# A change to a kernel

A Trainium2 kernel in Tile. Each change is traced through the code before it is run; then its result is given, and at the end why.

## The inputs

From the reference program:

~~~python
kernel_name = 'mk_adaln_d1_jaxref_r2_28e614'
~~~

The reference program's inputs, by name, type and shape:

~~~text
L0_attn_u: float32 [4, 1024, 2048]
L0_attn_Lambda_ri: float32 [64, 2]
L0_attn_p_ri: float32 [64, 2]
L0_attn_q_ri: float32 [64, 2]
L0_attn_Vc_ri: float32 [64, 64, 2]
L0_attn_Ct_ri: float32 [1, 64, 2]
L0_attn_Bp: float32 [64, 1]
L0_attn_D: float32 [1]
L0_attn_log_step: float32 [1]
L0_ffn_W: float32 [2048, 2048]
L0_ffn_bias: float32 [2048]
L0_ffn_A: float32 [16, 16, 2048]
L0_ffn_Bf: float32 [16, 2048, 16]
L0_ffn_coeffs: float32 [16]
L0_ffn_scales: float32 [16]
L0_c: float32 [4, 2048]
L0_wmod: float32 [2048, 12288]
~~~

## The kernel

This version passes the check below.

~~~python
from contextlib import ExitStack
import numpy as np
import concourse.bass as bass
import concourse.tile as tile
from concourse import mybir, bass_isa
from concourse.bass import ds
from concourse.masks import make_identity
from concourse._compat import with_exitstack
F32 = mybir.dt.float32
F16 = mybir.dt.float16
I32 = mybir.dt.int32
AF = mybir.ActivationFunctionType
ALU = mybir.AluOpType
AX = mybir.AxisListType
MUL, ADD, SUB = ALU.mult, ALU.add, ALU.subtract
PSUM = bass.MemoryType.PSUM
DRAM = bass.MemoryType.DRAM
RED = bass_isa.ReduceOp
P = 128
D = 2048
NB = 4
NC = D // P
HC = NC // 2
NU = 16
LNMAX = 46.0
FP_TOP = 4096.0
class Net:
    def __init__(self, ctx, tc, io):
        self.ctx, self.tc, self.nc, self.io = ctx, tc, tc.nc, io
        self.cst = ctx.enter_context(tc.tile_pool(name="cst", bufs=1))
        self.dram = ctx.enter_context(tc.tile_pool(name="scr", bufs=1, space=DRAM))
        self.acc = ctx.enter_context(tc.tile_pool(name="acc", bufs=5, space=PSUM))
        self.tps = ctx.enter_context(tc.tile_pool(name="tps", bufs=2, space=PSUM))
        self.mps = ctx.enter_context(tc.tile_pool(name="mps", bufs=1, space=PSUM))
    def const(self, name, shape, dt=F32):
        return self.cst.tile(shape, dt, tag=name, name=name)
    def pow2(self, pool, m, n, name, top=FP_TOP):
        v = self.nc.vector
        s = pool.tile([P, n], F32, tag=name + "_s", name=name + "_s")
        inv = pool.tile([P, n], F32, tag=name + "_i", name=name + "_i")
        v.tensor_scalar(inv, m, 1e-30, None, ALU.max)
        v.tensor_scalar(inv.bitcast(I32), inv.bitcast(I32), 0x7F800000, None, ALU.bitwise_and)
        v.tensor_scalar(inv, inv, 1.0 / top, None, MUL)
        v.reciprocal(s, inv)
        return s, inv
    def allmax(self, pool, m, n, name):
        r = pool.tile([P, n], F32, tag=name + "_r", name=name + "_r")
        self.nc.gpsimd.partition_all_reduce(r, m, P, RED.absmax)
        return r
    def rstd(self, pool, var, out, n, name):
        v = self.nc.vector
        ve = pool.tile([P, n], F32, tag=name + "_v", name=name + "_v")
        t = pool.tile([P, n], F32, tag=name + "_t", name=name + "_t")
        v.tensor_scalar(ve, var, 1e-5, None, ADD)
        self.nc.scalar.activation(t, ve, AF.Sqrt)
        v.reciprocal(out, t)
        v.tensor_tensor(t, out, out, MUL)
        v.tensor_tensor(t, t, ve, MUL)
        v.tensor_scalar(t, t, -0.5, 1.5, MUL, ADD)
        v.tensor_tensor(out, out, t, MUL)
    def s4(self, pool):
        nc, io = self.nc, self.io
        v = nc.vector
        tt, tsc, stt = v.tensor_tensor, v.tensor_scalar, v.scalar_tensor_tensor
        def T(shape, name, dt=F32):
            return pool.tile(shape, dt, tag=name, name=name)
        vec = T([P, 4, 2], "s4vec")
        vc = T([P, 64, 2], "s4vc")
        for h in range(2):
            hp = slice(64 * h, 64 * h + 64)
            nc.scalar.dma_start(out=vec[hp, 0, :], in_=io["Lambda_ri"])
            nc.scalar.dma_start(out=vec[hp, 1, :], in_=io["p_ri"])
            nc.scalar.dma_start(out=vec[hp, 2, :], in_=io["q_ri"])
            nc.scalar.dma_start(out=vec[hp, 3, :], in_=io["Ct_ri"].rearrange("o n c -> (o n) c"))
            nc.scalar.dma_start(out=vc[hp], in_=io["Vc_ri"])
        bp = T([P, 64], "s4bp")
        nc.sync.dma_start(out=bp, in_=io["Bp"].rearrange("m o -> (m o)").partition_broadcast(P))
        ls = T([P, 1], "s4ls")
        nc.sync.dma_start(out=ls, in_=io["log_step"].partition_broadcast(P))
        cs = T([P, 2, D], "s4cs")
        nc.sync.dma_start(out=cs, in_=io["t_cs"].partition_broadcast(P))
        csk = T([P, 2, 16], "s4csk")
        nc.sync.dma_start(out=csk, in_=io["t_csk"])
        tw = T([P, 2, 16, 16], "s4tw")
        nc.sync.dma_start(out=tw, in_=io["t_tw"])
        dft = T([P, 2, P], "s4dft")
        nc.sync.dma_start(out=dft, in_=io["t_dft"])
        z = T([P, 4], "s4z")
        mag = 12582912.0
        tsc(z[:, 0:1], ls, -1.4426950408889634, mag, MUL, ADD)
        tsc(z[:, 0:1], z[:, 0:1], mag, None, SUB)
        stt(z[:, 1:2], z[:, 0:1], -0.693359375, ls, MUL, SUB)
        stt(z[:, 1:2], z[:, 0:1], 2.12194440e-4, z[:, 1:2], MUL, ADD)
        co = [1 / 5040, 1 / 720, 1 / 120, 1 / 24, 1 / 6, 0.5, 1.0, 1.0]
        tsc(z[:, 2:3], z[:, 1:2], co[0], co[1], MUL, ADD)
        for c in co[2:]:
            tsc(z[:, 2:3], z[:, 2:3], z[:, 1:2], c, MUL, ADD)
        tsc(z[:, 3:4], z[:, 0:1], 128.0, 8388608.0, ADD, MUL)
        zi = T([P, 1], "s4zi", I32)
        v.tensor_copy(zi, z[:, 3:4])
        ts2 = T([P, 1], "s4ts")
        tt(ts2, z[:, 2:3], zi.bitcast(F32), MUL)
        vb = T([P, 2, 64], "s4vb")
        bq = T([P, 2], "s4bq")
        for c in range(2):
            tt(vb[:, c, :], vc[:, :, c], bp, MUL)
        v.tensor_reduce(bq, vb, AX.X, ADD)
        coef = T([P, 8], "s4coef")
        t8 = T([P, 8], "s4t8")
        lo, hi = slice(0, 64), slice(64, 128)
        lam, pv, qv, ct = (vec[:, i, :] for i in range(4))
        for i, (x, y) in enumerate(((ct, bq), (ct, pv), (qv, bq), (qv, pv))):
            re, im = t8[:, 2 * i : 2 * i + 1], t8[:, 2 * i + 1 : 2 * i + 2]
            tt(re, x[:, 0:1], y[:, 0:1], MUL)
            stt(re, x[:, 1:2], y[:, 1:2], re, MUL, ADD)
            tt(im, x[:, 1:2], y[:, 0:1], MUL)
            stt(im, x[:, 0:1], y[:, 1:2], im, MUL, SUB)
        t8v = t8.rearrange("p (v c) -> p v c", c=2)
        cov = coef.rearrange("p (v c) -> p v c", c=2)
        v.tensor_copy(coef[lo], t8[lo])
        tsc(cov[hi, :, 0], t8v[hi, :, 1], -1.0, None, MUL)
        v.tensor_copy(cov[hi, :, 1], t8v[hi, :, 0])
        nl = T([P, 2], "s4nl")
        tsc(nl, lam, -1.0, None, MUL)
        fa = T([P, 2], "s4fa")
        v.tensor_copy(fa[lo, 0:1], nl[lo, 0:1])
        v.tensor_copy(fa[hi, 0:1], lam[hi, 1:2])
        v.memset(fa[lo, 1:2], 0.0)
        tsc(fa[hi, 1:2], ts2[hi], -1.0, None, MUL)
        rp = self.mps.tile([P, 16, 8], F32, tag="m", name="s4rp")
        w = 512
        for c0 in range(0, D, w):
            cc, sc = cs[:, 0, ds(c0, w)], cs[:, 1, ds(c0, w)]
            wi = pool.tile([P, w], F32, tag="s4wi", name="s4wi", bufs=2)
            wr = pool.tile([P, w], F32, tag="s4wr", name="s4wr", bufs=2)
            nu = pool.tile([P, w], F32, tag="s4nu", name="s4nu", bufs=2)
            tsc(wi, sc, ts2, None, MUL)
            stt(wi, cc, nl[:, 1:2], wi, MUL, ADD)
            nc.scalar.activation(wr, cc, AF.Square, scale=nl[:, 0:1])
            tsc(nu, sc, fa[:, 1:2], None, MUL)
            stt(nu, cc, fa[:, 0:1], nu, MUL, ADD)
            nc.scalar.activation(wi, wi, AF.Square)
            tt(wr, wr, wi, ADD)
            v.reciprocal(wr, wr)
            tt(nu, nu, wr, MUL)
            for c in range(w // P):
                g = c0 // P + c
                nc.tensor.matmul(
                    rp[:, g, :], nu[:, ds(P * c, P)], coef,
                    start=(g == 0), stop=(g == NC - 1), skip_group_check=True,
                )
        r = T([P, 8, 16], "s4R")
        v.tensor_copy(r.rearrange("p v k -> p k v"), rp)
        ck, sk = csk[:, 0, :], csk[:, 1, :]
        n16 = [0]
        def new():
            n16[0] += 1
            return T([P, 16], f"s4q{n16[0]}")
        def cmul(xr, xi, yr, yi, conj=False):
            zr, zm, t, u = new(), new(), new(), new()
            tt(zr, xr, yr, MUL)
            tt(t, xi, yi, MUL)
            tt(zr, zr, t, ADD if conj else SUB)
            tt(zm, xi, yr, MUL)
            tt(u, xr, yi, MUL)
            tt(zm, zm, u, SUB if conj else ADD)
            return zr, zm
        mr, mi = cmul(r[:, 2], r[:, 3], r[:, 4], r[:, 5])
        dr, di, d2, t = new(), new(), new(), new()
        tt(dr, ck, r[:, 6], MUL)
        tsc(dr, dr, 1.0, None, ADD)
        tt(di, ck, r[:, 7], MUL)
        tt(d2, dr, dr, MUL)
        tt(t, di, di, MUL)
        tt(d2, d2, t, ADD)
        v.reciprocal(d2, d2)
        tt(d2, d2, ck, MUL)
        qr, qi = cmul(mr, mi, dr, di, conj=True)
        tt(qr, qr, d2, MUL)
        tt(qi, qi, d2, MUL)
        tt(qr, r[:, 0], qr, SUB)
        tt(qi, r[:, 1], qi, SUB)
        ar, ai = cmul(ck, sk, qr, qi)
        def bc(x):
            return x.unsqueeze(1).to_broadcast([P, 16, 16])
        zz = T([P, 2, 16], "s4zz")
        w1, w2 = T([P, 16, 16], "s4w1"), T([P, 16, 16], "s4w2")
        for o, (x, y, op) in enumerate(((ar, ai, SUB), (ai, ar, ADD))):
            tt(w1, tw[:, 0], bc(x), MUL)
            tt(w2, tw[:, 1], bc(y), MUL)
            tt(w1, w1, w2, op)
            v.tensor_reduce(zz[:, o, :], w1, AX.X, ADD)
        kp = self.mps.tile([P, 16], F32, tag="m", name="s4kp")
        for c in range(2):
            nc.tensor.matmul(kp, dft[:, c, :], zz[:, c, :], start=(c == 0), stop=(c == 1))
        return kp
    def toeplitz(self, pool):
        nc, v = self.nc, self.nc.vector
        kk = pool.tile([P, 16], F32, tag="kk", name="kk")
        kp = self.s4(pool)
        v.tensor_copy(kk, kp)
        dt = pool.tile([1, 1], F32, tag="dt", name="dt")
        nc.sync.dma_start(out=dt, in_=self.io["D"].unsqueeze(0))
        v.tensor_tensor(kk[0:1, 0:1], kk[0:1, 0:1], dt, ADD)
        m = pool.tile([P, 1], F32, tag="km", name="km")
        v.tensor_reduce(m, kk, AX.X, ALU.max, apply_absolute_value=True)
        s, self.kinv = self.pow2(self.cst, self.allmax(pool, m, 1, "km"), 1, "ks")
        v.tensor_scalar(kk, kk, s, None, MUL)
        kd = self.dram.tile([P + D], F32, tag="kd", name="kd")
        z = pool.tile([1, P], F32, tag="kz", name="kz")
        v.memset(z, 0.0)
        nc.sync.dma_start(out=kd[0:P].unsqueeze(0), in_=z)
        nc.sync.dma_start(out=kd[P:].rearrange("(a b) -> a b", b=16), in_=kk)
        rows = self.dram.tile([P * (P + D)], F32, tag="kr", name="kr")
        nc.sync.dma_start(out=rows.rearrange("(s n) -> s n", s=P), in_=kd.partition_broadcast(P))
        kb = pool.tile([P, D], F32, tag="kb", name="kb")
        src = bass.AP(tensor=rows.tensor, offset=rows.offset + P, ap=[[P + D - 1, P], [1, D]])
        nc.sync.dma_start(out=kb, in_=src)
        kv = kb.rearrange("p (m e t) -> p m e t", e=2, t=P)
        ev, od = kv[:, :, 0, :], kv[:, :, 1, :]
        self.kf = []
        for f in range(3):
            hi = self.kpool.tile([P, HC * P], F16, tag=f"kh{f}", name=f"kh{f}")
            lo = self.kpool.tile([P, HC * P], F16, tag=f"kl{f}", name=f"kl{f}")
            h3, l3 = (x.rearrange("p (m t) -> p m t", t=P) for x in (hi, lo))
            if f == 0:
                src = ev
            else:
                src = pool.tile([P, HC, P], F32, tag="kdif", name="kdif")
                if f == 1:
                    v.tensor_scalar(src[:, 0:1], ev[:, 0:1], -1.0, None, MUL)
                    v.tensor_tensor(src[:, 1:], od[:, 0 : HC - 1], ev[:, 1:], SUB)
                else:
                    v.tensor_tensor(src, od, ev, SUB)
            v.tensor_copy(h3, src)
            v.tensor_tensor(l3, src, h3, SUB)
            self.kf.append((hi, lo))
    def prep_mod(self, pool):
        nc, v = self.nc, self.nc.vector
        c = pool.tile([P, NB, 16], F32, tag="mc", name="mc")
        nc.sync.dma_start(out=c, in_=self.io["c"].rearrange("b (p j) -> p b j", j=16))
        th = pool.tile([P, NB, 16], F32, tag="mth", name="mth")
        nc.scalar.activation(th, c, AF.Tanh, scale=0.5)
        v.tensor_scalar(th, th, 0.5, 0.5, MUL, ADD)
        v.tensor_tensor(th, th, c, MUL)
        self.sct = self.const("sct", [P, 16, 8, NB])
        v.tensor_copy(
            self.sct.rearrange("p j r b -> p r b j"),
            th.unsqueeze(1).to_broadcast([P, 8, NB, 16]),
        )
    def mod_begin(self):
        self.modps = self.mps.tile([P, 512], F32, tag="m", name="modps")
    def mod_load(self, pool, sec, j):
        w = pool.tile([P, D], F32, tag="wm", name="wm")
        src = self.io["wmod"].rearrange("(p j) n -> p j n", j=16)
        self.nc.sync.dma_start(out=w, in_=src[:, j, ds(sec * D, D)])
        return w
    def mod_mm(self, w, j):
        for g in range(4):
            self.nc.tensor.matmul(
                self.modps[32 * g : 32 * g + 32, :],
                self.sct[:, j].rearrange("p r b -> p (r b)"),
                w[:, ds(512 * g, 512)],
                start=(j == 0), stop=(j == 15), skip_group_check=True,
            )
    def mod_column(self, pool, name, plus_one):
        nc, v = self.nc, self.nc.vector
        row = pool.tile([P, 512], F32, tag="mg0", name="mrow")
        nc.scalar.copy(row, self.modps)
        ps = self.tps.tile([P, 4, P], F32, tag="t", name="mtp")
        for c in range(4):
            nc.tensor.transpose(ps[:, c, :], row[:, ds(P * c, P)], self.ident)
        col = self.const(name, [P, NC, NB])
        src = ps.rearrange("p c (q r) -> p q c r", r=32)[:, :, :, 0:NB]
        dst = col.rearrange("p (q c) b -> p q c b", c=4)
        v.tensor_scalar(dst, src, plus_one, None, ADD)
        return col
    def mod_gate(self, pool, name, bias=None):
        nc, v = self.nc, self.nc.vector
        g = pool.tile([P, 512], F32, tag="mg0", name="mg0")
        v.tensor_copy(g, self.modps)
        m = pool.tile([P, 512], F32, tag="mg1", name="mg1")
        nc.scalar.activation(m, g, AF.Abs)
        v.tensor_scalar(m, m, 0.25, None, ALU.max)
        v.tensor_scalar(g, g, 0.0, 2.0, ALU.is_ge, MUL)
        v.scalar_tensor_tensor(g, g, 1.0, m, SUB, MUL)
        outs = [g]
        if bias is not None:
            bt = pool.tile([P, 512], F32, tag="mg2", name="mg2")
            for q in range(4):
                nc.sync.dma_start(out=bt[32 * q : 32 * q + 32], in_=bias[ds(512 * q, 512)].partition_broadcast(32))
            v.tensor_tensor(bt, bt, g, MUL)
            outs.append(bt)
        res = []
        for i, t in enumerate(outs):
            dr = self.dram.tile([NB, D], F32, tag=f"{name}{i}", name=f"{name}{i}")
            for q in range(4):
                nc.sync.dma_start(out=dr[:, ds(512 * q, 512)], in_=t[32 * q : 32 * q + NB])
            res.append(dr)
        return res
    def fold_scale(self, pool, mul, add, name, winv=None):
        v = self.nc.vector
        if winv is not None:
            for t in (mul, add):
                v.tensor_tensor(t, t, winv.unsqueeze(2).to_broadcast([P, NC, NB]), MUL)
        b = pool.tile([P, 2, NB], F32, tag="fsb", name="fsb")
        for i, t in enumerate((mul, add)):
            v.tensor_reduce(b[:, i, :], t.rearrange("p c b -> p b c"), AX.X, ALU.max, apply_absolute_value=True)
        m = pool.tile([P, NB], F32, tag="fsm", name="fsm")
        v.scalar_tensor_tensor(m, b[:, 0, :], LNMAX, b[:, 1, :], MUL, ADD)
        s, inv = self.pow2(self.cst, self.allmax(pool, m, NB, name), NB, name)
        for t in (mul, add):
            v.tensor_tensor(t, t, s.unsqueeze(1).to_broadcast([P, NC, NB]), MUL)
        return inv
    def prep_lora(self, pool, tmp):
        nc, v, io = self.nc, self.nc.vector, self.io
        ws = pool.tile([P, 2, 2], F32, tag="lws", name="lws")
        for i, n in enumerate(("coeffs", "scales")):
            x = io[n]
            for k in range(2):
                src = bass.AP(tensor=x.tensor, offset=x.offset + 8 * k, ap=[[1, 8], [0, 16], [1, 1]])
                nc.sync.dma_start(out=ws[:, i, k : k + 1], in_=src)
        a = tmp.tile([P, 2, D], F32, tag="we", name="la")
        nc.sync.dma_start(out=a, in_=io["A"].rearrange("e r d -> (e r) d").rearrange("(k p) d -> p k d", p=P))
        am = pool.tile([P, 2], F32, tag="lam", name="lam")
        v.tensor_reduce(am, a, AX.X, ALU.max, apply_absolute_value=True)
        sa, ia = self.pow2(pool, am, 2, "lsa")
        wt = pool.tile([P, 2], F32, tag="lwt", name="lwt")
        v.tensor_tensor(wt, ws[:, 0, :], ws[:, 1, :], MUL)
        v.tensor_tensor(wt, wt, ia, MUL)
        self.lad = self.dram.tile([HC, P, 2, 2, 2, P], F16, tag="lad", name="lad")
        for k in range(2):
            v.tensor_scalar(a[:, k], a[:, k], sa[:, k : k + 1], None, MUL)
            for h in range(2):
                hl = tmp.tile([P, 2, 1024], F16, tag="wch", name="lah", bufs=2)
                ah = a[:, k, ds(1024 * h, 1024)]
                nc.scalar.copy(hl[:, 0], ah)
                v.tensor_tensor(hl[:, 1], ah, hl[:, 0], SUB)
                for x in range(2):
                    nc.sync.dma_start(
                        out=self.lad[:, :, k, x, h].rearrange("c p d -> p c d"),
                        in_=hl[:, x].rearrange("p (c d) -> p c d", d=P),
                    )
        b = tmp.tile([P, 2, D], F32, tag="we", name="lb")
        nc.sync.dma_start(out=b, in_=io["BfT"].rearrange("(k p) o -> p k o", p=P))
        for k in range(2):
            v.tensor_scalar(b[:, k], b[:, k], wt[:, k : k + 1], None, MUL)
        bm = pool.tile([P, 1], F32, tag="lbm", name="lbm")
        v.tensor_reduce(bm, b, AX.XY, ALU.max, apply_absolute_value=True)
        sb, self.linv = self.pow2(self.cst, self.allmax(pool, bm, 1, "lbm"), 1, "lsb")
        self.bh = pool.tile([P, 2, D], F16, tag="lbh", name="lbh")
        self.bl = pool.tile([P, 2, D], F16, tag="lbl", name="lbl")
        for k in range(2):
            v.tensor_scalar(b[:, k], b[:, k], sb, None, MUL)
            nc.scalar.copy(self.bh[:, k], b[:, k])
            v.tensor_tensor(self.bl[:, k], b[:, k], self.bh[:, k], SUB)
        self.winv = self.const("winv", [P, NC])
        self.wcd = self.dram.tile([2, 7, P, HC, 2, 512], F16, tag="wcd", name="wcd")
    def merge(self, pool, tmp, c):
        nc, v = self.nc, self.nc.vector
        la = tmp.tile([P, 2, 2, 2, P], F16, tag="lac", name="lac")
        nc.sync.dma_start(out=la, in_=self.lad[c])
        we = tmp.tile([P, 2, D], F32, tag="we", name="we")
        for h in range(2):
            nc.sync.dma_start(out=we[:, h], in_=self.io["WT"][ds(P * (c + HC * h), P), :])
        for h in range(2):
            for q in range(4):
                ps = self.acc.tile([P, 512], F32, tag="a", name="lps")
                osl = ds(512 * q, 512)
                n = 0
                for k in range(2):
                    for x, y in ((0, self.bh), (0, self.bl), (1, self.bh)):
                        nc.tensor.matmul(ps, la[:, k, x, h], y[:, k, osl], start=(n == 0), stop=(n == 5))
                        n += 1
                v.scalar_tensor_tensor(we[:, h, osl], ps, self.linv, we[:, h, osl], MUL, ADD)
                yield
        m = pool.tile([P, 1], F32, tag="wem", name="wem")
        v.tensor_reduce(m, we, AX.XY, ALU.max, apply_absolute_value=True)
        s, inv = self.pow2(pool, m, 1, "wes")
        for h in range(2):
            v.tensor_copy(self.winv[:, c + HC * h : c + HC * h + 1], inv)
            nc.scalar.activation(we[:, h], we[:, h], AF.Copy, scale=s)
        yield
        b11, b12 = we[:, 0, 0:1024], we[:, 0, 1024:2048]
        b21, b22 = we[:, 1, 0:1024], we[:, 1, 1024:2048]
        combos = ((b11, b22, ADD), (b11,), (b12, b22, SUB), (b21, b11, SUB), (b22,), (b11, b12, ADD), (b21, b22, ADD))
        for i, cb in enumerate(combos):
            if len(cb) == 1:
                t = cb[0]
            else:
                t = tmp.tile([P, 1024], F32, tag="wct", name="wct")
                nc.gpsimd.tensor_tensor(t, cb[0], cb[1], cb[2])
            hl = tmp.tile([P, 2, 2, 512], F16, tag="wch", name="wch", bufs=2)
            tv = t.rearrange("p (q n) -> p q n", n=512)
            nc.scalar.copy(hl[:, :, 0, :], tv)
            v.tensor_tensor(hl[:, :, 1, :], tv, hl[:, :, 0, :], SUB)
            nc.sync.dma_start(out=self.wcd[:, i, :, c].rearrange("q p h n -> p q h n"), in_=hl)
            yield
    def normalize(self, pl, x, tag):
        nc, v = self.nc, self.nc.vector
        st = pl["sm"].tile([P, 4, 6], F32, tag="st" + tag, name="st" + tag)
        for q in range(4):
            v.bn_stats(st[:, q], x[:, ds(512 * q, 512)])
        mv = pl["sm"].tile([P, 2], F32, tag="mv" + tag, name="mv" + tag)
        v.bn_aggr(mv, st)
        rs = pl["sm"].tile([P, 1], F32, tag="rs" + tag, name="rs" + tag)
        self.rstd(pl["sm"], mv[:, 1:2], rs, 1, "r" + tag)
        n = pl["n"].tile([P, D], F32, tag="n", name="n" + tag)
        v.tensor_scalar(n, x, mv[:, 0:1], rs, SUB, MUL)
        return n
    def conv_load(self, pl, r):
        x = pl["x"].tile([P, D], F32, tag="x", name="x")
        self.nc.sync.dma_start(out=x, in_=self.io["x"][ds(P * r, P), :])
        return x
    def conv_prep(self, pl, r, x):
        nc, v = self.nc, self.nc.vector
        b = r // 8
        n = self.normalize(pl, x, "1")
        hs = [[pl["h"].tile([P, HC, P], F16, tag=f"h{f}{x}", name=f"h{f}{x}") for x in range(2)] for f in range(3)]
        for c0 in range(0, NC, 4):
            tp = self.tps.tile([P, 4, P], F32, tag="t", name="tp")
            t = pl["t"].tile([P, 4, P], F32, tag="t", name="t")
            for k in range(4):
                c = c0 + k
                nc.tensor.transpose(tp[:, k], n[:, ds(P * c, P)], self.ident)
                nc.scalar.activation(
                    t[:, k], tp[:, k], AF.Identity,
                    bias=self.sa[:, c, b : b + 1], scale=self.ca[:, c, b : b + 1],
                )
            tv = t.rearrange("p (i e) n -> p i e n", e=2)
            sm = pl["t"].tile([P, 2, P], F32, tag="sm", name="sm")
            v.tensor_tensor(sm, tv[:, :, 0, :], tv[:, :, 1, :], ADD)
            for f, src in enumerate((sm, tv[:, :, 1, :], tv[:, :, 0, :])):
                hi, lo = (x[:, c0 // 2 : c0 // 2 + 2] for x in hs[f])
                nc.scalar.copy(hi, src)
                v.tensor_tensor(lo, src, hi, SUB)
        return hs
    def conv_mm(self, pl, hs):
        nc, v = self.nc, self.nc.vector
        y = pl["y"].tile([P, D], F32, tag="y", name="y")
        yv = y.rearrange("p (j e t) -> p j e t", e=2, t=P)
        for q in range(2):
            last = 4 * q + 3
            for f in range(3):
                ps = self.acc.tile([P, 4, P], F32, tag="a", name=f"y{f}")
                pf = ps.rearrange("p j t -> p (j t)")
                for i in range(last + 1):
                    o = P * max(0, i - 4 * q)
                    k0 = P * max(0, 4 * q - i)
                    n = 512 - o
                    n3 = 0
                    for x, z in ((0, 0), (0, 1), (1, 0)):
                        nc.tensor.matmul(
                            pf[:, o:512], hs[f][x][:, i], self.kf[f][z][:, ds(k0, n)],
                            start=(i == 0 and n3 == 0), stop=(i == last and n3 == 2),
                        )
                        n3 += 1
                if f == 0:
                    qs = pl["t"].tile([P, 4, P], F32, tag="qs", name="qs")
                    nc.scalar.copy(qs, ps)
                else:
                    v.tensor_tensor(yv[:, 4 * q : 4 * q + 4, f - 1, :], ps, qs, ADD)
        return y
    def conv_post(self, pl, r, x, y):
        nc, v = self.nc, self.nc.vector
        v.tensor_tensor(y, y, self.gat, MUL)
        v.tensor_tensor(y, y, x, ADD)
        nc.sync.dma_start(out=self.x1d[r], in_=y)
        n = self.normalize(pl, y, "2")
        for c0 in range(0, NC, 4):
            nt = pl["nt"].tile([P, 4, P], F32, tag="nt", name="nt")
            tp = self.tps.tile([P, 4, P], F32, tag="t", name="tp2")
            for k in range(4):
                nc.tensor.transpose(tp[:, k], n[:, ds(P * (c0 + k), P)], self.ident)
            nc.scalar.copy(nt, tp)
            nc.sync.dma_start(out=self.n2d[r // 2][:, c0 : c0 + 4, r % 2, :], in_=nt)
    def gate_tile(self, pool, dr, b, inv, tag, cols=None):
        t = pool.tile([P, D], F32, tag=tag, name=tag)
        self.nc.sync.dma_start(out=t, in_=dr[b].partition_broadcast(P))
        for s in inv:
            self.nc.vector.tensor_scalar(t, t, s, None, MUL)
        return t
    def left(self, pl, u):
        nc, v = self.nc, self.nc.vector
        b = u // 4
        t = pl["t"].tile([P, NC, 2, P], F32, tag="t", name="gt")
        for q in range(4):
            for h in range(2):
                sl = slice(HC * h + 2 * q, HC * h + 2 * q + 2)
                nc.sync.dma_start(out=t[:, sl], in_=self.n2d[u][:, sl])
                for c in range(sl.start, sl.stop):
                    nc.scalar.activation(
                        t[:, c], t[:, c], AF.Identity,
                        bias=self.sb[:, c, b : b + 1], scale=self.cb[:, c, b : b + 1],
                    )
        a11, a12 = t[:, 0:HC, 0, :], t[:, HC:NC, 0, :]
        a21, a22 = t[:, 0:HC, 1, :], t[:, HC:NC, 1, :]
        combos = {
            0: (a11, a22, ADD), 2: (a11,), 1: (a21, a22, ADD), 4: (a11, a12, ADD),
            3: (a22,), 6: (a12, a22, SUB), 5: (a21, a11, SUB),
        }
        res = {}
        for i, cb in combos.items():
            hl = pl["l"].tile([P, HC, 2, P], F16, tag="l", name="lf")
            if len(cb) == 1:
                s = cb[0]
            else:
                s = pl["s"].tile([P, HC, P], F32, tag="s", name="ls")
                v.tensor_tensor(s, cb[0], cb[1], cb[2])
            nc.scalar.copy(hl[:, :, 0, :], s)
            v.tensor_tensor(hl[:, :, 1, :], s, hl[:, :, 0, :], SUB)
            nc.sync.dma_start(out=self.lfd[u, i], in_=hl)
            res[i] = hl
        return res
    def left_load(self, pl, u, i):
        hl = pl["l"].tile([P, HC, 2, P], F16, tag="l", name="lf")
        self.nc.sync.dma_start(out=hl, in_=self.lfd[u, i])
        return hl
    def left_again(self, pl, u):
        return {i: self.left_load(pl, u, i) for i in ORDER}
    def ffn_unit(self, pl, u, q, lf, wc):
        nc, v = self.nc, self.nc.vector
        ps = {}
        def prod(i, name):
            first = name not in ps
            if first:
                ps[name] = self.acc.tile([P, 512], F32, tag="a", name="f" + name)
            n = 0
            for k in range(HC):
                for x, y in ((0, 0), (0, 1), (1, 0)):
                    nc.tensor.matmul(
                        ps[name], lf[i][:, k, x, :], wc[i][:, k, y, :],
                        start=(first and n == 0), stop=(n == 3 * HC - 1), skip_group_check=True,
                    )
                    n += 1
        def copy(name, tag):
            t = pl["e"].tile([P, 512], F32, tag=tag, name=tag)
            nc.scalar.copy(t, ps[name])
            return t
        xs = []
        for r in range(2):
            x = pl["o"].tile([P, 2, 512], F32, tag="o", name="xo")
            src = self.x1d[2 * u + r].rearrange("p (h n) -> p h n", h=2)[:, :, ds(512 * q, 512)]
            nc.sync.dma_start(out=x, in_=src)
            v.tensor_tensor(x, x, self.gbias, ADD)
            xs.append(x)
        def finish(r, h, cv):
            t = pl["e"].tile([P, 512], F32, tag="fin", name="fin")
            v.tensor_tensor(t, cv, self.gbt[:, h], MUL)
            v.tensor_tensor(xs[r][:, h], xs[r][:, h], t, ADD)
        prod(0, "X")
        s1 = copy("X", "s1")
        prod(2, "Y")
        s3 = copy("Y", "s3")
        prod(1, "Z")
        s2 = copy("Z", "s2")
        v.tensor_tensor(s3, s3, s2, SUB)
        v.tensor_tensor(s1, s1, s3, ADD)
        prod(4, "Y")
        c12 = copy("Y", "c12")
        finish(0, 1, c12)
        prod(3, "Z")
        c21 = copy("Z", "c21")
        finish(1, 0, c21)
        v.tensor_tensor(s3, s3, c12, SUB)
        v.tensor_tensor(s3, s3, c21, ADD)
        prod(6, "X")
        v.tensor_tensor(s3, s3, ps["X"], ADD)
        finish(0, 0, s3)
        prod(5, "V")
        v.tensor_tensor(s1, s1, ps["V"], ADD)
        finish(1, 1, s1)
        for r in range(2):
            dst = self.io["out"][ds(256 * u + P * r, P), :].rearrange("p (h n) -> p h n", h=2)[:, :, ds(512 * q, 512)]
            nc.sync.dma_start(out=dst, in_=xs[r])
ORDER = (0, 2, 1, 4, 3, 6, 5)
STEPS = 7
@with_exitstack
def net(ctx: ExitStack, tc: tile.TileContext, io):
    nc = tc.nc
    k = Net(ctx, tc, io)
    k.ident = k.const("ident", [P, P])
    make_identity(nc, k.ident)
    k.x1d = k.dram.tile([32, P, D], F32, tag="x1d", name="x1d")
    k.n2d = k.dram.tile([NU, P, NC, 2, P], F32, tag="n2d", name="n2d")
    k.lfd = k.dram.tile([NU, 7, P, HC, 2, P], F16, tag="lfd", name="lfd")
    with tc.tile_pool(name="wm", bufs=3) as wmp, tc.tile_pool(name="msm", bufs=1) as msm, \
            tc.tile_pool(name="kt", bufs=1) as k.kpool:
        k.prep_mod(msm)
        with tc.tile_pool(name="st", bufs=1) as stp:
            k.toeplitz(stp)
        def section(sec):
            for q in range(16):
                if q == 0:
                    k.mod_begin()
                k.mod_mm(k.mod_load(wmp, sec, q), q)
                yield
            if sec == 0:
                k.sa = k.mod_column(msm, "sa", 0.0)
                k.hinv = k.fold_scale(msm, k.ca, k.sa, "fs1")
            elif sec == 1:
                k.ca = k.mod_column(msm, "ca", 1.0)
            elif sec == 2:
                k.gad, = k.mod_gate(msm, "gad")
            elif sec == 4:
                k.cb = k.mod_column(msm, "cb", 1.0)
            elif sec == 3:
                k.sb = k.mod_column(msm, "sb", 0.0)
            else:
                k.gbd = k.mod_gate(msm, "gbd", io["bias"])
            yield
        for sec in (1, 0):
            for _ in section(sec):
                pass
        pools = {}
        with ExitStack() as p1:
            for name, bufs in (("lora", 1), ("mrg", 1), ("x", 4), ("n", 2), ("h", 2), ("t", 2), ("y", 2), ("sm", 4), ("g", 1), ("nt", 2)):
                pools[name] = p1.enter_context(tc.tile_pool(name="p1" + name, bufs=bufs, reuse_waits="tile"))
            pl = pools
            def rest():
                yield from section(2)
                k.prep_lora(pl["lora"], pl["mrg"])
                yield
                for c in range(HC):
                    yield from k.merge(pl["lora"], pl["mrg"], c)
                for sec in (4, 3, 5):
                    yield from section(sec)
                k.ginv = k.fold_scale(msm, k.cb, k.sb, "fs2", k.winv)
                yield
            fill = rest()
            xs, hs = {}, {}
            for r in range(2):
                xs[r] = k.conv_load(pl, r)
            hs[0] = k.conv_prep(pl, 0, xs[0])
            for _ in range(18):
                next(fill)
            for r in range(32):
                if r + 2 < 32:
                    xs[r + 2] = k.conv_load(pl, r + 2)
                if r + 1 < 32:
                    hs[r + 1] = k.conv_prep(pl, r + 1, xs[r + 1])
                b = r // 8
                if r % 8 == 0:
                    k.gat = k.gate_tile(pl["g"], k.gad, b, [k.hinv[:, b : b + 1], k.kinv], "gat")
                y = k.conv_mm(pl, hs.pop(r))
                k.conv_post(pl, r, xs.pop(r), y)
                for _ in range(STEPS):
                    next(fill, None)
            for _ in fill:
                pass
    with ExitStack() as p2:
        pl = {}
        for name, bufs in (("w", 1), ("t", 1), ("s", 1), ("l", 8), ("o", 3), ("e", 1), ("g", 1)):
            pl[name] = p2.enter_context(tc.tile_pool(name="p2" + name, bufs=bufs, reuse_waits="tile"))
        for q in range(2):
            lf, wc = {}, {}
            make = k.left if q == 0 else k.left_again
            if q == 0:
                lf[0] = make(pl, 0)
            else:
                lf[0] = {}
            for i in ORDER:
                w = pl["w"].tile([P, HC, 2, 512], F16, tag=f"w{i}", name=f"w{i}")
                nc.sync.dma_start(out=w, in_=k.wcd[q, i])
                wc[i] = w
                if q == 1:
                    lf[0][i] = k.left_load(pl, 0, i)
            for u in range(NU):
                b = u // 4
                if u % 4 == 0:
                    ts_ = []
                    for i in range(2):
                        t = pl["g"].tile([P, 2, 512], F32, tag=f"gb{i}", name=f"gb{i}")
                        src = k.gbd[i][b].rearrange("(h n) -> h n", h=2)[:, ds(512 * q, 512)]
                        nc.sync.dma_start(out=t, in_=src.partition_broadcast(P))
                        ts_.append(t)
                    k.gbt, k.gbias = ts_
                    nc.vector.tensor_scalar(k.gbt, k.gbt, k.ginv[:, b : b + 1], None, MUL)
                k.ffn_unit(pl, u, q, lf.pop(u), wc)
                if u + 1 < NU:
                    lf[u + 1] = make(pl, u + 1)
def tables():
    n = D
    kv = np.arange(n)
    cs = np.stack([np.cos(np.pi * kv / n), np.sin(np.pi * kv / n)]).astype(np.float32)
    k1 = np.arange(P)[:, None]
    kk = k1 + P * np.arange(16)[None]
    csk = np.stack([np.cos(np.pi * kk / n), np.sin(np.pi * kk / n)], 1).astype(np.float32)
    ph = 2 * np.pi * (kk[:, None, :] * np.arange(16)[None, :, None] % n) / n
    tw = np.stack([np.cos(ph), np.sin(ph)], 1).astype(np.float32)
    a = 2 * np.pi * ((k1 * np.arange(P)[None]) % P) / P
    dft = (np.stack([np.cos(a), -np.sin(a)], 1) / n).astype(np.float32)
    return dict(t_cs=cs, t_csk=csk, t_tw=tw, t_dft=dft)
def layout(inputs):
    g = {n.removeprefix("L0_attn_").removeprefix("L0_ffn_").removeprefix("L0_"): np.asarray(a) for n, a in inputs.items()}
    r = {n: g[n] for n in ("Lambda_ri", "p_ri", "q_ri", "Vc_ri", "Ct_ri", "Bp", "D", "log_step", "bias", "A", "coeffs", "scales", "c", "wmod")}
    r["x"] = g["u"].reshape(-1, D)
    r["WT"] = g["W"].T
    r["BfT"] = g["Bf"].transpose(0, 2, 1).reshape(-1, D)
    r.update(tables())
    return {n: np.ascontiguousarray(a) for n, a in r.items()}
def kernel(**inputs):
    import concourse.bacc as _bacc
    from concourse.bass_utils import run_bass_kernel_spmd as _run
    nc = _bacc.Bacc("TRN2", target_bir_lowering=False, num_devices=1)
    arrays, io = {}, {}
    for name, a in layout(inputs).items():
        arrays[f"in_{name}"] = a
        io[name] = nc.dram_tensor(f"in_{name}", a.shape, mybir.dt.from_np(a.dtype), kind="ExternalInput").ap()
    io["out"] = nc.dram_tensor("out_0", (NB * 1024, D), F32, kind="ExternalOutput").ap()
    with tile.TileContext(nc) as tc:
        net(tc, io)
    r = _run(nc, [arrays], core_ids=[0])
    return r.results[0]["out_0"].reshape(NB, 1024, D)
~~~

## The check

Each version is built for the chip and then run in the instruction-level simulator with its race detector on. The run must end, and the outputs must be finite and agree with the reference within bounds. A version can fail by a data race, a semaphore race, a deadlock, NaN or inf, wrong values, a read of memory that it has not written, or a refusal by the build. The simulator fills memory that was never written with NaN and refuses most reads of bytes that still belong to an earlier tile. Tile gives a tile its slot at its first write; tiles of one tag take their slots in the order in which the code first writes them, while other ready work may be reordered; a deadlock over slots is found when the kernel is built.

## Change 1, to the kernel above

~~~diff
--- before.py
+++ after.py
@@ -38,7 +38,7 @@
         v = self.nc.vector
         s = pool.tile([P, n], F32, tag=name + "_s", name=name + "_s")
         inv = pool.tile([P, n], F32, tag=name + "_i", name=name + "_i")
-        v.tensor_scalar(inv, m, 1e-30, None, ALU.max)
+        v.tensor_scalar(inv, m, 1e-18, None, ALU.max)
         v.tensor_scalar(inv.bitcast(I32), inv.bitcast(I32), 0x7F800000, None, ALU.bitwise_and)
         v.tensor_scalar(inv, inv, 1.0 / top, None, MUL)
         v.reciprocal(s, inv)
@@ -127,7 +127,7 @@
         v.tensor_copy(fa[hi, 0:1], lam[hi, 1:2])
         v.memset(fa[lo, 1:2], 0.0)
         tsc(fa[hi, 1:2], ts2[hi], -1.0, None, MUL)
-        rp = self.mps.tile([P, 16, 8], F32, tag="m", name="s4rp")
+        rp = self.tps.tile([P, 16, 8], F32, tag="t", name="s4rp")
         w = 512
         for c0 in range(0, D, w):
             cc, sc = cs[:, 0, ds(c0, w)], cs[:, 1, ds(c0, w)]
@@ -190,14 +190,18 @@
             tt(w2, tw[:, 1], bc(y), MUL)
             tt(w1, w1, w2, op)
             v.tensor_reduce(zz[:, o, :], w1, AX.X, ADD)
-        kp = self.mps.tile([P, 16], F32, tag="m", name="s4kp")
+        kp = self.tps.tile([P, 16], F32, tag="t", name="s4kp")
         for c in range(2):
             nc.tensor.matmul(kp, dft[:, c, :], zz[:, c, :], start=(c == 0), stop=(c == 1))
         return kp
-    def toeplitz(self, pool):
+    def toeplitz(self, pool, others):
         nc, v = self.nc, self.nc.vector
         kk = pool.tile([P, 16], F32, tag="kk", name="kk")
-        kp = self.s4(pool)
+        with self.tc.high_priority():
+            kp = self.s4(pool)
+        for o in others:
+            for _ in o:
+                pass
         v.tensor_copy(kk, kp)
         dt = pool.tile([1, 1], F32, tag="dt", name="dt")
         nc.sync.dma_start(out=dt, in_=self.io["D"].unsqueeze(0))
@@ -321,26 +325,15 @@
                 src = bass.AP(tensor=x.tensor, offset=x.offset + 8 * k, ap=[[1, 8], [0, 16], [1, 1]])
                 nc.sync.dma_start(out=ws[:, i, k : k + 1], in_=src)
         a = tmp.tile([P, 2, D], F32, tag="we", name="la")
-        nc.sync.dma_start(out=a, in_=io["A"].rearrange("e r d -> (e r) d").rearrange("(k p) d -> p k d", p=P))
+        nc.sync.dma_start(out=a, in_=io["A"].rearrange("c p k h d -> p c k (h d)"))
         am = pool.tile([P, 2], F32, tag="lam", name="lam")
-        v.tensor_reduce(am, a, AX.X, ALU.max, apply_absolute_value=True)
+        av = a.rearrange("p k d -> p (k d)").rearrange("p (c k d) -> p k c d", c=HC, k=2)
+        v.tensor_reduce(am, av, AX.XY, ALU.max, apply_absolute_value=True)
         sa, ia = self.pow2(pool, am, 2, "lsa")
         wt = pool.tile([P, 2], F32, tag="lwt", name="lwt")
         v.tensor_tensor(wt, ws[:, 0, :], ws[:, 1, :], MUL)
         v.tensor_tensor(wt, wt, ia, MUL)
-        self.lad = self.dram.tile([HC, P, 2, 2, 2, P], F16, tag="lad", name="lad")
-        for k in range(2):
-            v.tensor_scalar(a[:, k], a[:, k], sa[:, k : k + 1], None, MUL)
-            for h in range(2):
-                hl = tmp.tile([P, 2, 1024], F16, tag="wch", name="lah", bufs=2)
-                ah = a[:, k, ds(1024 * h, 1024)]
-                nc.scalar.copy(hl[:, 0], ah)
-                v.tensor_tensor(hl[:, 1], ah, hl[:, 0], SUB)
-                for x in range(2):
-                    nc.sync.dma_start(
-                        out=self.lad[:, :, k, x, h].rearrange("c p d -> p c d"),
-                        in_=hl[:, x].rearrange("p (c d) -> p c d", d=P),
-                    )
+        self.lsa = sa
         b = tmp.tile([P, 2, D], F32, tag="we", name="lb")
         nc.sync.dma_start(out=b, in_=io["BfT"].rearrange("(k p) o -> p k o", p=P))
         for k in range(2):
@@ -358,8 +351,13 @@
         self.wcd = self.dram.tile([2, 7, P, HC, 2, 512], F16, tag="wcd", name="wcd")
     def merge(self, pool, tmp, c):
         nc, v = self.nc, self.nc.vector
+        lf = tmp.tile([P, 2, 2, P], F32, tag="laf", name="laf")
+        nc.sync.dma_start(out=lf, in_=self.io["A"][c])
         la = tmp.tile([P, 2, 2, 2, P], F16, tag="lac", name="lac")
-        nc.sync.dma_start(out=la, in_=self.lad[c])
+        for k in range(2):
+            v.tensor_scalar(lf[:, k], lf[:, k], self.lsa[:, k : k + 1], None, MUL)
+        nc.scalar.copy(la[:, 0], lf)
+        v.tensor_tensor(la[:, 1], lf, la[:, 0], SUB)
         we = tmp.tile([P, 2, D], F32, tag="we", name="we")
         for h in range(2):
             nc.sync.dma_start(out=we[:, h], in_=self.io["WT"][ds(P * (c + HC * h), P), :])
@@ -370,32 +368,49 @@
                 n = 0
                 for k in range(2):
                     for x, y in ((0, self.bh), (0, self.bl), (1, self.bh)):
-                        nc.tensor.matmul(ps, la[:, k, x, h], y[:, k, osl], start=(n == 0), stop=(n == 5))
+                        nc.tensor.matmul(ps, la[:, x, k, h], y[:, k, osl], start=(n == 0), stop=(n == 5))
                         n += 1
                 v.scalar_tensor_tensor(we[:, h, osl], ps, self.linv, we[:, h, osl], MUL, ADD)
                 yield
-        m = pool.tile([P, 1], F32, tag="wem", name="wem")
-        v.tensor_reduce(m, we, AX.XY, ALU.max, apply_absolute_value=True)
-        s, inv = self.pow2(pool, m, 1, "wes")
+        m = pool.tile([P, 4], F32, tag="wem", name="wem")
+        for h in range(2):
+            for q in range(2):
+                j = tmp.tile([P, 1024], F32, tag="wct", name="wsq")
+                i = 2 * h + q
+                nc.scalar.activation(j, we[:, h, ds(1024 * q, 1024)], AF.Square, accum_out=m[:, i : i + 1])
+        mm = pool.tile([P, 1], F32, tag="wmm", name="wmm")
+        v.tensor_reduce(mm, m, AX.X, ADD)
+        nc.scalar.activation(mm, mm, AF.Sqrt)
+        s, inv = self.pow2(pool, mm, 1, "wes")
         for h in range(2):
             v.tensor_copy(self.winv[:, c + HC * h : c + HC * h + 1], inv)
             nc.scalar.activation(we[:, h], we[:, h], AF.Copy, scale=s)
         yield
         b11, b12 = we[:, 0, 0:1024], we[:, 0, 1024:2048]
         b21, b22 = we[:, 1, 0:1024], we[:, 1, 1024:2048]
-        combos = ((b11, b22, ADD), (b11,), (b12, b22, SUB), (b21, b11, SUB), (b22,), (b11, b12, ADD), (b21, b22, ADD))
-        for i, cb in enumerate(combos):
-            if len(cb) == 1:
-                t = cb[0]
-            else:
-                t = tmp.tile([P, 1024], F32, tag="wct", name="wct")
-                nc.gpsimd.tensor_tensor(t, cb[0], cb[1], cb[2])
+        def put(i, t):
             hl = tmp.tile([P, 2, 2, 512], F16, tag="wch", name="wch", bufs=2)
             tv = t.rearrange("p (q n) -> p q n", n=512)
             nc.scalar.copy(hl[:, :, 0, :], tv)
             v.tensor_tensor(hl[:, :, 1, :], tv, hl[:, :, 0, :], SUB)
             nc.sync.dma_start(out=self.wcd[:, i, :, c].rearrange("q p h n -> p q h n"), in_=hl)
-            yield
+        put(0, b11)
+        put(1, b21)
+        yield
+        put(2, b22)
+        t1 = tmp.tile([P, 1024], F32, tag="wct", name="wct")
+        v.tensor_tensor(t1, b12, b11, SUB)
+        put(4, t1)
+        yield
+        v.tensor_tensor(b12, b22, b12, SUB)
+        put(6, b12)
+        yield
+        v.tensor_tensor(b11, b12, b11, ADD)
+        put(5, b11)
+        yield
+        v.tensor_tensor(b21, b21, b11, SUB)
+        put(3, b21)
+        yield
     def normalize(self, pl, x, tag):
         nc, v = self.nc, self.nc.vector
         st = pl["sm"].tile([P, 4, 6], F32, tag="st" + tag, name="st" + tag)
@@ -406,7 +421,12 @@
         rs = pl["sm"].tile([P, 1], F32, tag="rs" + tag, name="rs" + tag)
         self.rstd(pl["sm"], mv[:, 1:2], rs, 1, "r" + tag)
         n = pl["n"].tile([P, D], F32, tag="n", name="n" + tag)
-        v.tensor_scalar(n, x, mv[:, 0:1], rs, SUB, MUL)
+        if tag in ACTNORM:
+            mb = pl["sm"].tile([P, 1], F32, tag="mb" + tag, name="mb" + tag)
+            v.scalar_tensor_tensor(mb, mv[:, 0:1], -1.0, rs, MUL, MUL)
+            nc.scalar.activation(n, x, AF.Identity, bias=mb, scale=rs)
+        else:
+            v.tensor_scalar(n, x, mv[:, 0:1], rs, SUB, MUL)
         return n
     def conv_load(self, pl, r):
         x = pl["x"].tile([P, D], F32, tag="x", name="x")
@@ -416,13 +436,15 @@
         nc, v = self.nc, self.nc.vector
         b = r // 8
         n = self.normalize(pl, x, "1")
-        hs = [[pl["h"].tile([P, HC, P], F16, tag=f"h{f}{x}", name=f"h{f}{x}") for x in range(2)] for f in range(3)]
+        hc = [pl["h"].tile([P, NC, P], F16, tag=f"hc{x}", name=f"hc{x}") for x in range(2)]
+        hs = [pl["h"].tile([P, HC, P], F16, tag=f"hs{x}", name=f"hs{x}") for x in range(2)]
         for c0 in range(0, NC, 4):
             tp = self.tps.tile([P, 4, P], F32, tag="t", name="tp")
             t = pl["t"].tile([P, 4, P], F32, tag="t", name="t")
             for k in range(4):
+                nc.tensor.transpose(tp[:, k], n[:, ds(P * (c0 + k), P)], self.ident)
+            for k in range(4):
                 c = c0 + k
-                nc.tensor.transpose(tp[:, k], n[:, ds(P * c, P)], self.ident)
                 nc.scalar.activation(
                     t[:, k], tp[:, k], AF.Identity,
                     bias=self.sa[:, c, b : b + 1], scale=self.ca[:, c, b : b + 1],
@@ -430,36 +452,39 @@
             tv = t.rearrange("p (i e) n -> p i e n", e=2)
             sm = pl["t"].tile([P, 2, P], F32, tag="sm", name="sm")
             v.tensor_tensor(sm, tv[:, :, 0, :], tv[:, :, 1, :], ADD)
-            for f, src in enumerate((sm, tv[:, :, 1, :], tv[:, :, 0, :])):
-                hi, lo = (x[:, c0 // 2 : c0 // 2 + 2] for x in hs[f])
-                nc.scalar.copy(hi, src)
-                v.tensor_tensor(lo, src, hi, SUB)
-        return hs
+            for (hi, lo), src, sl in ((hc, t, slice(c0, c0 + 4)), (hs, sm, slice(c0 // 2, c0 // 2 + 2))):
+                nc.scalar.copy(hi[:, sl], src)
+                v.tensor_tensor(lo[:, sl], src, hi[:, sl], SUB)
+        return hc, hs
     def conv_mm(self, pl, hs):
         nc, v = self.nc, self.nc.vector
+        hc, hs = hs
         y = pl["y"].tile([P, D], F32, tag="y", name="y")
         yv = y.rearrange("p (j e t) -> p j e t", e=2, t=P)
+        def family(ps, f, q, first, stop):
+            pf = ps.rearrange("p j t -> p (j t)")
+            last = 4 * q + 3
+            for i in range(last + 1):
+                o = P * max(0, i - 4 * q)
+                k0 = P * max(0, 4 * q - i)
+                for x, z in ((0, 0), (0, 1), (1, 0)):
+                    h = hs[x][:, i] if f == 0 else hc[x][:, 2 * i + 2 - f]
+                    nc.tensor.matmul(
+                        pf[:, o:512], h, self.kf[f][z][:, ds(k0, 512 - o)],
+                        start=first, stop=(i == last and (x, z) == (1, 0)), skip_group_check=True,
+                    )
+                    first = False
         for q in range(2):
-            last = 4 * q + 3
-            for f in range(3):
-                ps = self.acc.tile([P, 4, P], F32, tag="a", name=f"y{f}")
-                pf = ps.rearrange("p j t -> p (j t)")
-                for i in range(last + 1):
-                    o = P * max(0, i - 4 * q)
-                    k0 = P * max(0, 4 * q - i)
-                    n = 512 - o
-                    n3 = 0
-                    for x, z in ((0, 0), (0, 1), (1, 0)):
-                        nc.tensor.matmul(
-                            pf[:, o:512], hs[f][x][:, i], self.kf[f][z][:, ds(k0, n)],
-                            start=(i == 0 and n3 == 0), stop=(i == last and n3 == 2),
-                        )
-                        n3 += 1
-                if f == 0:
-                    qs = pl["t"].tile([P, 4, P], F32, tag="qs", name="qs")
-                    nc.scalar.copy(qs, ps)
-                else:
-                    v.tensor_tensor(yv[:, 4 * q : 4 * q + 4, f - 1, :], ps, qs, ADD)
+            jj = slice(4 * q, 4 * q + 4)
+            pa = self.acc.tile([P, 4, P], F32, tag="a", name="ya")
+            family(pa, 0, q, True, False)
+            qs = pl["t"].tile([P, 4, P], F32, tag="qs", name="qs")
+            nc.scalar.copy(qs, pa)
+            pb = self.acc.tile([P, 4, P], F32, tag="a", name="yb")
+            family(pb, 2, q, True, True)
+            v.tensor_tensor(yv[:, jj, 1, :], pb, qs, ADD)
+            family(pa, 1, q, False, True)
+            nc.scalar.copy(yv[:, jj, 0, :], pa)
         return y
     def conv_post(self, pl, r, x, y):
         nc, v = self.nc, self.nc.vector
@@ -495,22 +520,26 @@
                     )
         a11, a12 = t[:, 0:HC, 0, :], t[:, HC:NC, 0, :]
         a21, a22 = t[:, 0:HC, 1, :], t[:, HC:NC, 1, :]
-        combos = {
-            0: (a11, a22, ADD), 2: (a11,), 1: (a21, a22, ADD), 4: (a11, a12, ADD),
-            3: (a22,), 6: (a12, a22, SUB), 5: (a21, a11, SUB),
-        }
         res = {}
-        for i, cb in combos.items():
+        def put(i, s):
             hl = pl["l"].tile([P, HC, 2, P], F16, tag="l", name="lf")
-            if len(cb) == 1:
-                s = cb[0]
-            else:
-                s = pl["s"].tile([P, HC, P], F32, tag="s", name="ls")
-                v.tensor_tensor(s, cb[0], cb[1], cb[2])
             nc.scalar.copy(hl[:, :, 0, :], s)
             v.tensor_tensor(hl[:, :, 1, :], s, hl[:, :, 0, :], SUB)
             nc.sync.dma_start(out=self.lfd[u, i], in_=hl)
             res[i] = hl
+        def comb(x, y, op, tag):
+            t = pl["s"].tile([P, HC, P], F32, tag=tag, name=tag)
+            v.tensor_tensor(t, x, y, op)
+            return t
+        put(0, a11)
+        s1 = comb(a21, a22, ADD, "s1")
+        put(4, s1)
+        s2 = comb(s1, a11, SUB, "s2")
+        put(5, s2)
+        put(1, a12)
+        put(6, comb(a11, a21, SUB, "s1"))
+        put(2, comb(a12, s2, SUB, "s1"))
+        put(3, a22)
         return res
     def left_load(self, pl, u, i):
         hl = pl["l"].tile([P, HC, 2, P], F16, tag="l", name="lf")
@@ -549,31 +578,30 @@
             v.tensor_tensor(t, cv, self.gbt[:, h], MUL)
             v.tensor_tensor(xs[r][:, h], xs[r][:, h], t, ADD)
         prod(0, "X")
-        s1 = copy("X", "s1")
+        p1 = copy("X", "p1")
+        prod(4, "Y")
+        p5 = copy("Y", "p5")
+        prod(5, "Z")
+        p6 = copy("Z", "p6")
+        prod(1, "X")
+        finish(0, 0, ps["X"])
+        v.tensor_tensor(p6, p6, p1, ADD)
+        prod(6, "Z")
+        p7 = copy("Z", "p7")
+        v.tensor_tensor(p5, p5, p1, ADD)
+        v.tensor_tensor(p7, p7, p5, ADD)
+        finish(1, 1, p7)
         prod(2, "Y")
-        s3 = copy("Y", "s3")
-        prod(1, "Z")
-        s2 = copy("Z", "s2")
-        v.tensor_tensor(s3, s3, s2, SUB)
-        v.tensor_tensor(s1, s1, s3, ADD)
-        prod(4, "Y")
-        c12 = copy("Y", "c12")
-        finish(0, 1, c12)
+        v.tensor_tensor(p6, p6, ps["Y"], ADD)
+        finish(0, 1, p6)
         prod(3, "Z")
-        c21 = copy("Z", "c21")
-        finish(1, 0, c21)
-        v.tensor_tensor(s3, s3, c12, SUB)
-        v.tensor_tensor(s3, s3, c21, ADD)
-        prod(6, "X")
-        v.tensor_tensor(s3, s3, ps["X"], ADD)
-        finish(0, 0, s3)
-        prod(5, "V")
-        v.tensor_tensor(s1, s1, ps["V"], ADD)
-        finish(1, 1, s1)
+        v.tensor_tensor(p1, p1, ps["Z"], ADD)
+        finish(1, 0, p1)
         for r in range(2):
             dst = self.io["out"][ds(256 * u + P * r, P), :].rearrange("p (h n) -> p h n", h=2)[:, :, ds(512 * q, 512)]
             nc.sync.dma_start(out=dst, in_=xs[r])
-ORDER = (0, 2, 1, 4, 3, 6, 5)
+ORDER = (0, 4, 5, 1, 6, 2, 3)
+ACTNORM = "2"
 STEPS = 7
 @with_exitstack
 def net(ctx: ExitStack, tc: tile.TileContext, io):
@@ -587,8 +615,6 @@
     with tc.tile_pool(name="wm", bufs=3) as wmp, tc.tile_pool(name="msm", bufs=1) as msm, \
             tc.tile_pool(name="kt", bufs=1) as k.kpool:
         k.prep_mod(msm)
-        with tc.tile_pool(name="st", bufs=1) as stp:
-            k.toeplitz(stp)
         def section(sec):
             for q in range(16):
                 if q == 0:
@@ -609,9 +635,8 @@
             else:
                 k.gbd = k.mod_gate(msm, "gbd", io["bias"])
             yield
-        for sec in (1, 0):
-            for _ in section(sec):
-                pass
+        with tc.tile_pool(name="st", bufs=1) as stp:
+            k.toeplitz(stp, [section(1), section(0)])
         pools = {}
         with ExitStack() as p1:
             for name, bufs in (("lora", 1), ("mrg", 1), ("x", 4), ("n", 2), ("h", 2), ("t", 2), ("y", 2), ("sm", 4), ("g", 1), ("nt", 2)):
@@ -629,15 +654,16 @@
                 yield
             fill = rest()
             xs, hs = {}, {}
+            for r in range(3):
+                xs[r] = k.conv_load(pl, r)
             for r in range(2):
-                xs[r] = k.conv_load(pl, r)
-            hs[0] = k.conv_prep(pl, 0, xs[0])
+                hs[r] = k.conv_prep(pl, r, xs[r])
             for _ in range(18):
                 next(fill)
             for r in range(32):
-                if r + 2 < 32:
-                    xs[r + 2] = k.conv_load(pl, r + 2)
-                if r + 1 < 32:
+                if r + 3 < 32:
+                    xs[r + 3] = k.conv_load(pl, r + 3)
+                if 0 < r < 31:
                     hs[r + 1] = k.conv_prep(pl, r + 1, xs[r + 1])
                 b = r // 8
                 if r % 8 == 0:
@@ -696,6 +722,7 @@
     r = {n: g[n] for n in ("Lambda_ri", "p_ri", "q_ri", "Vc_ri", "Ct_ri", "Bp", "D", "log_step", "bias", "A", "coeffs", "scales", "c", "wmod")}
     r["x"] = g["u"].reshape(-1, D)
     r["WT"] = g["W"].T
+    r["A"] = g["A"].reshape(2, P, 2, HC, P).transpose(3, 1, 0, 2, 4)
     r["BfT"] = g["Bf"].transpose(0, 2, 1).reshape(-1, D)
     r.update(tables())
     return {n: np.ascontiguousarray(a) for n, a in r.items()}
~~~

### Trace

1. Hunks in order.
 - `pow2`: floor 1e-30 becomes 1e-18.
 - `s4`: `rp` and `kp` move from `mps` tag "m" to `tps` tag "t" (2 banks).
 - `toeplitz`: takes generators, runs `s4` under `high_priority`, then both sections, then copies `kp`.
 - `prep_lora`: A arrives pre-permuted; the `lad` scratch goes.
 - `merge`: scales `laf` itself, norm by Square with `accum_out`, new B combinations written in place.
 - `normalize`: tag "2" on ScalarE.
 - `conv_prep` / `conv_mm`: `hc`, `hs` replace six tiles; `pa` is accumulated twice.
 - `left` / `ffn_unit` / `ORDER`: a seven-product scheme.
 - `net`: loads three ahead, preps two before the loop.
 - `layout`: A reshaped.

2. Does holding `kp` across the sections lock `tps`? First writes go `rp`, `kp`, `mtp` (section 1), `mtp` (section 0), on two slots. `rp` is freed by `v.tensor_copy(r.rearrange(...), rp)`, which precedes `kp` in the data flow. The first `mtp` needs only that slot. The second needs either the first's slot, freed by `v.tensor_scalar(dst, src, plus_one...)`, or `kp`'s, freed by `v.tensor_copy(kk, kp)`. That copy depends only on the two `kp` matmuls and is ready work, so it may go ahead of blocked transposes. No cycle. `modps` has "m" to itself, and the PSUM total stays 5+2+1 = 8 banks.

3. Is the bank state right for `rp`? Only g=0 has `start`; it clears the whole bank, and g=1..15 write disjoint 8-column groups without it. The Trainium skill's PSUM page says such matmuls overwrite where the bit is clear. Nothing else starts in that bank while `rp` lives.

4. Layout of A. Rows are k*128+p and columns 1024h+128c+j; `reshape(2, P, 2, HC, P).transpose(3, 1, 0, 2, 4)` gives (c,p,k,h,j). `io["A"][c]` is [128,2,2,128], the shape of `laf`. In `prep_lora` the DMA destination is [128,2,2048] and the source [128,8,2,256]; do the shapes have to match? Both hold 4096 elements per partition, and the coefficient load `ws[:, i, k : k + 1]` already pairs [128,1] with an AP of [8,16,1], so likely only counts decide here. The run order is c,k,hd; `av` reads it as "p (c k d) -> p k c d" with d=256, so `am` is per k. Correct.

5. `la` is now (x,k,h): `nc.scalar.copy(la[:, 0], lf)` and the SUB fill both x halves before `la[:, x, k, h]` is read. `lsa_s` is bufs=1 in `lora` with no second writer.

6. The norm. Four Square calls fill m columns 0..3 before the ADD reduce. `wsq` tiles share "wct", each written and never read, so each frees after its writer. The root of 4096 squares is at least the maximum, hence scaled entries are below 8192. Four-term sums of entries with that norm stay below 16384, inside fp16. Typical entries land near 64 to 128, whose low part near 2^-5 is still a normal fp16 value. `winv` holds the same inverse for c and c+8.

7. In-place B algebra. t1 = b12-b11. `v.tensor_tensor(b12, b22, b12, SUB)` gives T3 = b22-b12. b11 becomes T3+b11 = T2. b21 becomes b21-T2 = -T4. Every `put` of an old value comes first in code, so the orderings are tracked hazards. `wcd` indices written: 0,1,2,4,6,5,3, all seven.

8. A side: s1 = a21+a22 (4), s2 = s1-a11 (5), a12 (1), a11-a21 (6), a12-s2 (2), a22 (3). With |t| < 8192 the four-term a12-s2 is below 32768. The second "s1" tile waits for `put(4)` and `s2`, both earlier. No lock.

9. `ffn_unit`: X = P1, then `prod(1,"X")` adds P2: C11. p6 = P6+P1. Z = P6+P7, copied to p7; p7 + (P5+P1) = C22. Y = P5+P3; p6+Y = P1+P6+P5+P3 = C12. Z then takes -P4; p1+Z = P1+P6+P7-P4 = C21. Finishes (0,0), (1,1), (0,1), (1,0) match. Each VectorE line has at most one PSUM tensor. Production order 0,4,5,1,6,2,3 equals use order, so eight "l" slots drain in order.

10. `conv_mm`, q=0: pa takes i=0 over 512 columns with `start`, i=3 over 128. The copy to `qs` reads it, then family 1 goes on with `first=False`. The parameter `stop` is ignored, so the flag is raised at the end of family 0; does that lose bits? The skill says `last_mm` has no observable effect, and `skip_group_check` is set. The copy is ordered before the later writes as a tracked WAR. q=1 starts at i=0, o=0, also full width. Index `2 * i + 2 - f` is odd for f=1, even for f=2, as in the old sources.

11. Rotation of x, h, n. r=0: x 0..3 live, 4 slots. r=1: load 4 waits for x0, freed in `conv_post(0)`, earlier in code. `hs[2]` at r=1 waits for `conv_mm(0)`. r=30 preps 31; r=31 preps none. The 18 `next` calls still finish section 2 (17 yields) and run `prep_lora` before `gat`.

12. Space in phase one, bytes per partition with small tiles at 32: wm 24576, msm 6784, kt 12288, cst 3904, lora 16736, mrg 32768 (with `laf` 2048), x 32768, n 16384, h 24576, t 10240, y 16384, sm 1920, g 8192, nt 4096. Sum 211616 against 212992: 1376 left. Phase two: w 114688, t 16384, s 8192, l 32768, o 12288, e 10240, g 8192, cst 3904 = 206656. Both fit, the first narrowly.

13. `mb` = -mean*rs, and Identity gives rs*x+mb, the same value. `tag in ACTNORM` is true only for "2". The 1e-18 floor lies far below any scale these inputs should produce.

14. No fault stands. The riskiest accesses are the second use of `pa`, closed by the retained bits and the tracked read in `nc.scalar.copy(qs, pa)`, and the phase-one space, closed by the byte sum with little spare. The forecast is a pass.

Verdict before the run: it passes the check (chance of passing: 84 in 100).

### Result

The version passed the check.

## Why change 1 passed

A near version was refused by the build:

~~~text
ValueError: Not enough space for pool "p1nt" with 4 kb per partition, max_allocated=0 in MemoryType.SB. There was 1.1875 kb per partition left
  Pool allocated at kernel.py:646
  line 742, in kernel: net(tc, io)
~~~

From that version to this one:

~~~diff
--- before.py
+++ after.py
@@ -376,5 +376,5 @@
         for h in range(2):
             for q in range(2):
-                j = tmp.tile([P, 1024], F32, tag="wct", name="wsq", bufs=2)
+                j = tmp.tile([P, 1024], F32, tag="wct", name="wsq")
                 i = 2 * h + q
                 nc.scalar.activation(j, we[:, h, ds(1024 * q, 1024)], AF.Square, accum_out=m[:, i : i + 1])
@@ -395,21 +395,20 @@
             v.tensor_tensor(hl[:, :, 1, :], tv, hl[:, :, 0, :], SUB)
             nc.sync.dma_start(out=self.wcd[:, i, :, c].rearrange("q p h n -> p q h n"), in_=hl)
-        def comb(x, y, op):
-            t = tmp.tile([P, 1024], F32, tag="wct", name="wct", bufs=2)
-            WENG(nc).tensor_tensor(t, x, y, op)
-            return t
         put(0, b11)
         put(1, b21)
         yield
         put(2, b22)
-        t3 = comb(b22, b12, SUB)
-        put(6, t3)
+        t1 = tmp.tile([P, 1024], F32, tag="wct", name="wct")
+        v.tensor_tensor(t1, b12, b11, SUB)
+        put(4, t1)
         yield
-        t2 = comb(t3, b11, ADD)
-        put(5, t2)
+        v.tensor_tensor(b12, b22, b12, SUB)
+        put(6, b12)
         yield
-        put(3, comb(b21, t2, SUB))
+        v.tensor_tensor(b11, b12, b11, ADD)
+        put(5, b11)
         yield
-        put(4, comb(b12, b11, SUB))
+        v.tensor_tensor(b21, b21, b11, SUB)
+        put(3, b21)
         yield
     def normalize(self, pl, x, tag):
@@ -604,6 +603,4 @@
 ORDER = (0, 4, 5, 1, 6, 2, 3)
 ACTNORM = "2"
-def WENG(nc):
-    return nc.vector
 STEPS = 7
 @with_exitstack
~~~

The tightest place in SBUF is phase one, while all ten `p1` pools are open together. The near version gave tag "wct" `bufs=2`, in `wsq` and in `comb`. A [128, 1024] F32 tile takes 4096 bytes per partition, so the second slot cost 4096 bytes. The build then had 1.1875 KB, 1216 bytes, left when "p1nt" asked for its 4096 (two slots of 2048), and refused: 2880 bytes short.

This version has one "wct" slot: `name="wsq")` without `bufs`, and only `t1` kept apart. The other three combinations are formed in place, as in `v.tensor_tensor(b12, b22, b12, SUB)`, so they need no second tile. The 4096 bytes come back, "p1nt" fits, and 1216 bytes remain.

In-place writing must not spoil the algebra. `t1` takes b12-b11 before b12 is overwritten, and `put(0, b11)`, `put(1, b21)` and `put(2, b22)` read the old blocks first. The chain gives b22-b12, that plus b11, and b21 minus that; with `t1` these are the same four values the near version wrote to indices 6, 5, 3 and 4.

The rule that decides the case comes from the message: every pool open at once must fit the partition. The usable size of about 208 KiB is the Trainium skill's SBUF page.

On a chip. No chip run of this version is shown, and a pass in the simulator leaves that open.

The trace in hindsight. Step 12 decided it by naming the narrow phase-one space, and step 7 closed the in-place order that makes it fit. Step 12 is false in "1376 left": its pool terms recount to 211616, but the message implies 1216 left, so 160 bytes go to something the printed lines do not show. Step 4 rested on a guess that "only counts decide" for the [128,2,2048] and [128,8,2,256] DMA shapes; the pass settles that this build takes it. The pass also settles step 2's slot order, at the build, and in the simulator step 10's accumulation into `pa` after `stop`. Step 13's "far below any scale" rests on inputs not printed.

To carry over. When a change adds scratch tiles to a kernel whose open pools nearly fill SBUF, sum every pool open together and count each extra `bufs` slot; where combinations are formed in place to save one, check that every old block is read first.
